# A change to a kernel

A Trainium2 kernel in raw Bass. Each change is traced through the code before it is run; then its result is given, and at the end why.

## The inputs

From the reference program:

~~~python
kernel_name = 'mk_macaron_d1_jaxref_r4_d8c627'
~~~

The reference program's inputs, by name, type and shape:

~~~text
L0_attn_resid: float32 [4, 1024, 512]
L0_attn_norm_w: float32 [512]
L0_attn_W_skip: float32 [512, 1024]
L0_attn_W_in: float32 [512, 1024]
L0_attn_conv_w: float32 [4, 1, 1024]
L0_attn_conv_b: float32 [1024]
L0_attn_W_delta_1: float32 [1024, 128]
L0_attn_W_delta_2: float32 [128, 1024]
L0_attn_b_delta_2: float32 [1024]
L0_attn_W_B: float32 [1024, 16]
L0_attn_W_C: float32 [1024, 16]
L0_attn_A_log: float32 [1024, 16]
L0_attn_W_D: float32 [1024]
L0_attn_W_out: float32 [1024, 512]
L0_ffn_W_up: float32 [2048, 512]
L0_ffn_W_gate: float32 [2048, 512]
L0_ffn_W_down: float32 [512, 2048]
~~~

## The kernel

This version passes the check below. Parts that the changes do not touch are left out, as marked.

~~~python
import numpy as np
import concourse.bass as bass
from concourse import mybir
from contextlib import ExitStack
P = 128
D, E, F, N, DD = 512, 1024, 2048, 16, 128
B, L = 4, 1024
TAPS = 4
TOK = B * L
CH = 256
TB = CH // P
NCH = TOK // CH
CPB = L // CH
DB, EB, FB = D // P, E // P, F // P
HE = EB // 2
CONV_STEPS = 2 + (TAPS - 1) * HE
STEPS = 2 * N
PAIRS = FB // 2
XSLOTS = 4
# ... lines 20 to 23 left out
PARTS = {"OM": EB, "DN1": FB, "DN2": FB, "SK_0": HE, "SK_1": HE, "IN_0": HE, "IN_1": HE}
PLANES = 4
BBS = STEPS // PLANES
SLOTS = [
    ["D2_1", "T1", ("OM", 0, 1)],
    ["YT_1", "BB_1", ("OM", 1, 3)],
    ["UG1_0", ("OM", 3, 4)],
# ... lines 31 to 50 stand in the diff
    ["UG2_3"],
    ["UG2_4"],
    ["BB_7", "UG2_5"],
# ... lines 54 to 72 stand in the diff
        if _lo == 0:
# ... lines 74 to 84 stand in the diff
def job_no(ph, i, name):
    p = PAIR_OF[name]
    size = {f: len(JOBS[f, p]) for f in PHASES}
    before = JOBS[ph, p].index(name)
    if ph != "fill":
        before += size["fill"]
    if ph == "loop":
        before = before + size["first"] - size["loop"] + size["loop"] * i
# ... lines 93 to 98 stand in the diff
    if ph == "first":
        return 1
    return 2 * i + (kind - 1) if ph == "loop" else (2 * NCH - 2 if ph == "last" else 2 * NCH - 1)
def ln_run(ph, i, kind):
    if ph in ("fill", "first"):
        return {"fill": 0, "first": 2}[ph] + {"1": 0, "p": 1, "n": 2}[kind]
    if ph == "loop":
        return 3 * i + {"1": 1, "2": 2, "p": 3, "n": 4}[kind]
    return 3 * NCH - 1 + (0 if ph == "last" else 1)
def rstd_run(ph, i, kind):
    if ph in ("fill", "first"):
# ... lines 110 to 113 left out
def need(eng, sem, value):
    if isinstance(value, int) and value <= 0:
        return
    eng.wait_ge(sem, value)
def macaron_kernel(nc, resid, norm_w, W_skip, W_in, conv_w, conv_b, W_delta_1, W_delta_2, b_delta_2, W_B, W_C,
                   A_log, W_D, W_out, W_up, W_gate, W_down, out):
    f32, f16, f8, i32 = mybir.dt.float32, mybir.dt.float16, mybir.dt.float8e4, mybir.dt.int32
# ... lines 121 to 126 left out
    with ctx:
        def sb(name, shape, dt=f32, where=ctx):
            return where.enter_context(nc.sbuf_tensor(name, shape, dt))
# ... lines 130 to 139 left out
        a_neg = sb("a_neg", [P, EB, N])
# ... lines 141 to 148 left out
        ident = sb("ident", [P, P])
# ... lines 150 to 161 left out
        down_sc = sb("down_sc", [P, 1])
        xs = sb("xs", [P, XSLOTS, TB, D])
        carry = sb("carry", [P, STEPS * HE])
# ... lines 165 to 179 left out
        hl = sb("hl", [P, FB, CH], f16)
        xrT = sb("xrT", [P, DB, CH])
        tmp = sb("tmp", [P, HE * CH])
        tmp_h = tmp[:, :].rearrange("p (e t) -> p e t", e=HE)
        xr = tmp[:, :].rearrange("p (t d) -> p t d", t=TB)
        xc = sb("xc", [P, EB, CH])
        xw = sb("xw", [P, HE, CH])
        gz = sb("gz", [P, EB, CH])
        d1 = sb("d1", [P, CH])
# ... lines 189 to 199 stand in the diff
        x_loaded, out_stored = sem("x_loaded"), sem("out_stored")
        raw_loaded = [sem(f"raw_loaded{m}") for m in range(3)]
        vec_loaded, alog_loaded = sem("vec_loaded"), sem("alog_loaded")
        win_loaded, wsk_loaded, wout_loaded = sem("win_loaded"), sem("wsk_loaded"), sem("wout_loaded")
        wd1_loaded, wd2_loaded, wbc_loaded = sem("wd1_loaded"), sem("wd2_loaded"), sem("wbc_loaded")
# ... lines 205 to 211 left out
        pair_ready = [sem(f"pair_ready{p}") for p in range(NPAIR)]
        pair_used = [sem(f"pair_used{p}") for p in range(NPAIR)]
        ub_ready, abar_ready = sem("ub_ready"), sem("abar_ready")
        scanned, hT_ready = sem("scanned"), sem("hT_ready")
        y_added = [sem("y_added0"), sem("y_added1")]
        carry_saved, c_copied = sem("carry_saved"), sem("c_copied")
# ... lines 218 to 231 left out
        def phases(eng, run):
            run("fill", -1)
            run("first", 0)
            with eng.Fori(1, NCH - 1) as i:
                run("loop", i)
            run("last", NCH - 1)
            run("drain", NCH)
        def at_slot(names, lag):
# ... lines 240 to 246 stand in the diff
            sp.dma_start(vrow[0:DB, :], norm_w.rearrange("(r p) -> r p", p=P)).then_inc(vec_loaded, 16)
            o = DB
            sp.dma_start(vrow[o:o + TAPS * EB, :], conv_w.rearrange("k o (r p) -> (k o r) p", p=P)).then_inc(vec_loaded, 16)
            o += TAPS * EB
            for v in (conv_b, b_delta_2, W_D):
                sp.dma_start(vrow[o:o + EB, :], v.rearrange("(r p) -> r p", p=P)).then_inc(vec_loaded, 16)
                o += EB
# ... lines 254 to 260 left out
            sp.dma_start(a_neg[:, :, :], A_log.rearrange("(e p) n -> p e n", p=P)).then_inc(alog_loaded, 16)
# ... lines 262 to 273 left out
            def store(ph, i):
                pr, before = job_no(ph, i, "DN2")
                sp.wait_ge(pair_used[pr], before + 1)
# ... lines 277 to 282 left out
            def run(ph, i):
# ... lines 284 to 295 left out
                if ph in ("loop", "last", "drain"):
# ... lines 297 to 300 left out
        def _(pool):
            def go():
                pool.sem_inc(pool_go, 1)
            pl = nc.gpsimd
            pl.memset(ident[:, :], 0.0).then_inc(const_zero, 1)
            pl.memset(ident16[:, :], 0.0).then_inc(const_zero, 1)
# ... lines 307 to 316 left out
            pl.tensor_scalar(a_neg[:, :, :], a_neg[:, :, :], -1.0, None, ALU.mult).then_inc(a_done, 1)
            pool.wait_ge(vec_step, 2)
            pool.wait_ge(q_saved, NQ * QB)
            pl.memset(abar[:, :, :, 0], 0.0).then_inc(abar_zero, 1)
            pool.wait_ge(dve_const, B + 3)
            def u_times_b(ph, i, s):
                S, half, n = STEPS * i + s, s // N, s % N
                if s % PLANES == 0 and s:
# ... lines 325 to 337 stand in the diff
                pr, before = job_no(ph, i, "BB_0")
                need(pool, pair_used[pr], before + 1)
                go()
            def rstd(ph, i, kind):
                r = rstd_run(ph, i, kind)
                need(pool, ln_moments, TB * ln_run(ph, i, kind) + TB)
                pl.tensor_tensor(rt[:, 0, :], mv[:, :, 1], eps_c[:, :], ALU.add).then_inc(rstd_step, 1)
                need(pool, rstd_step, 3 * r + 1)
                pl.tensor_tensor(rt[:, 1, :], rt[:, 0, :], mhalf_c[:, :], ALU.pow).then_inc(rstd_step, 1)
                need(pool, rstd_step, 3 * r + 2)
                pl.tensor_tensor(rt[:, 2, :], rt[:, 1, :], scale_c[:, :], ALU.mult).then_inc(rstd_step, 1)
            def rms(ph, i):
                k = i + 1
                need(pool, ln_moments, TB * ln_run(ph, i, "p") + TB)
                pl.tensor_tensor(rt[:, 0, :], mv[:, :, 1], eps_c[:, :], ALU.add).then_inc(rms_step, 1)
                need(pool, rms_step, 6 * k + 1)
                pl.tensor_tensor(rt[:, 1, :], rt[:, 0, :], mhalf_c[:, :], ALU.pow).then_inc(rms_step, 1)
                need(pool, rms_step, 6 * k + 2)
                pl.tensor_tensor(rt[:, 3, :], rt[:, 1, :], rt[:, 1, :], ALU.mult).then_inc(rms_step, 1)
                need(pool, rms_step, 6 * k + 3)
                pl.tensor_tensor(rt[:, 4, :], rt[:, 3, :], mv[:, :, 1], ALU.mult).then_inc(rms_step, 1)
                need(pool, rms_step, 6 * k + 4)
                pl.tensor_tensor(rt[:, 3, :], rt[:, 4, :], eps_c[:, :], ALU.add).then_inc(rms_step, 1)
                need(pool, rms_step, 6 * k + 5)
                pl.tensor_tensor(rt[:, 5, :], rt[:, 3, :], mhalf_c[:, :], ALU.pow).then_inc(rms_step, 1)
            def x12(ph, i):
                k = i + 1
                need(pool, xn_ready, TB * ln_run(ph, i, "p") + TB)
                go()
                slot = k % XSLOTS
                pl.tensor_tensor(xs[:, slot, :, :], xs[:, slot, :, :], xn[:, :, :], ALU.add).then_inc(x12_ready, 1)
            def hidden_low(ph, i, kind, p):
                g = PAIRS * ffn_run(ph, i, kind) + p
# ... lines 371 to 380 stand in the diff
                need(pool, xc_ready, 2 * i + 2)
# ... lines 382 to 412 stand in the diff
        @block.scalar
        def _(sc):
            ac = nc.scalar
            junk = ps[:, 0:4, :].rearrange("p a b -> p (a b)")
            for m in range(3):
                sc.wait_ge(raw_loaded[m], 16)
                for q in range(4):
                    if 4 * m + q:
                        sc.wait_ge(abs_ready, 4 * m + q)
                    ac.activation(junk, wraw[m][:, q * F:(q + 1) * F], ACT.Abs,
                                  accum_out=asum[:, m, q:q + 1]).then_inc(abs_ready, 1)
            sc.wait_ge(alog_loaded, 16)
            ac.activation(a_neg[:, :, :], a_neg[:, :, :], ACT.Exp).then_inc(a_exp, 1)
            def save_q(hb):
                m, part = hb // 2, hb % 2
                for b in range(QB):
                    sc.wait_ge(qt_ready, QB * hb + b + 1)
# ... lines 430 to 439 left out
            sc.wait_ge(vec_step, 2)
            sc.wait_ge(a_done, 1)
            sc.wait_ge(abar_zero, 1)
            sc.wait_ge(q_saved, NQ * QB)
            def exps(ph, i, s):
# ... lines 445 to 454 stand in the diff
                need(sc, pair_ready[pr], before + 1)
                return pr, pair[pr]
            def flat(pp):
                return pp.rearrange("p a b -> p (a b)")
            def x_high(ph, i, kind):
                pr, pp = ready(ph, i, f"T{kind}")
                ac.activation(xh[:, :, :].rearrange("p d t -> p (d t)"), flat(pp), ACT.Copy).then_inc(xh_ready, 1)
            def tanh_up(ph, i, kind, p):
                g = PAIRS * ffn_run(ph, i, kind) + p
                need(sc, hl_ready, g - 1)
                pr, pp = ready(ph, i, f"UG{kind}_{p}")
                ac.activation(act[:, p % 2, :], pp[:, 0, :], ACT.Tanh, scale=tanh_sc[:, 0:1]).then_inc(tanh_ready, 1)
            def hidden_high(ph, i, kind, p):
                pr, before = job_no(ph, i, f"UG{kind}_{p}")
# ... lines 469 to 471 left out
            def x_norm_T(ph, i):
                pr, pp = ready(ph, i, "Tp")
                for d in range(DB):
                    ins = ac.activation(xrT[:, d, :], flat(pp)[:, d * CH:(d + 1) * CH], ACT.Copy, scale=nw[:, d:d + 1])
                ins.then_inc(pair_used[pr], 1)
            def conv_in(ph, i, half):
                need(sc, conv_step, CONV_STEPS * (2 * (i + 1) + half))
                need(sc, x12_ready, i + 2)
                pr, pp = ready(ph, i, f"IN_{half}")
                ac.activation(cin[:, :, TAPS - 1:], flat(pp).rearrange("p (e t) -> p e t", e=HE), ACT.Copy)
                if half == 0:
                    need(sc, z_ready, 2 * i + 1)
                else:
                    need(sc, xw_ready, i + 1)
                for e in range(HE):
                    b = half * HE + e
                    w = cw[:, (TAPS - 1) * EB + b:(TAPS - 1) * EB + b + 1]
                    ins = ac.activation(xc[:, b, :], flat(pp)[:, e * CH:(e + 1) * CH], ACT.Identity, scale=w, bias=cb[:, b:b + 1])
                ins.then_inc(pair_used[pr], 1)
            def conv_tanh(i, half):
                c = i + 1
                need(sc, conv_step, CONV_STEPS * (2 * c + half + 1))
                need(sc, xc_ready, 2 * c + half)
                ac.activation(tmp_h, xc[:, half * HE:(half + 1) * HE, :], ACT.Tanh).then_inc(ctanh_ready, 1)
            def delta_rank(ph, i):
                pr, pp = ready(ph, i, "D1")
                ac.activation(d1[:, :], pp[:, 0, 0:CH], ACT.Copy).then_inc(pair_used[pr], 1)
            def b_and_c(ph, i):
                need(sc, c_copied, i + 1)
# ... lines 501 to 515 stand in the diff
                ac.activation(tmp_h, tmp_h, ACT.Exp, scale=-1.0).then_inc(sp_step, 1)
                need(sc, sp_step, 3 * (2 * c + half) + 2)
                ac.activation(tmp_h, tmp_h, ACT.Ln, bias=1.0).then_inc(sp_step, 1)
            def planes(ph, i, q):
                c = i + 1 if q == 0 else i
                need(sc, ub_ready, STEPS * c + PLANES * (q - 1))
                pr, pp = ready(ph, i, f"BB_{q}")
                ac.activation(bb[:, q % 2, :, :].rearrange("p n t -> p (n t)"), flat(pp), ACT.Copy).then_inc(pair_used[pr], 1)
            def skip_tanh(ph, i, half):
                pr, pp = ready(ph, i, f"SK_{half}")
# ... lines 526 to 572 stand in the diff
            v = nc.vector
            def go():
                ve.sem_inc(dve_go, 1)
            v.memset(keep[:, :], -1).then_inc(dve_const, 1)
            ve.wait_ge(dve_const, 1)
            for b in range(B):
                v.memset(keep[:, b * CPB:b * CPB + 1], 0).then_inc(dve_const, 1)
            v.memset(carry[:, :], 0.0).then_inc(dve_const, 1)
# ... lines 581 to 585 left out
            v.tensor_scalar(vcol[:, DB:DB + (TAPS + 1) * EB], vcol[:, DB:DB + (TAPS + 1) * EB], 0.5, None,
                            ALU.mult).then_inc(vec_step, 1)
            for m in range(3):
# ... lines 589 to 591 left out
                v.tensor_scalar(wscale[:, m:m + 1], ps[:, 6, m:m + 1], 1.0 / (F * D), TEPS, ALU.mult,
                                ALU.add).then_inc(scale_step, 1)
                ve.wait_ge(scale_step, 3 * m + 1)
                v.tensor_scalar(thr[:, 0, m:m + 1], wscale[:, m:m + 1], 0.5, None, ALU.mult).then_inc(scale_step, 1)
                v.tensor_scalar(thr[:, 1, m:m + 1], wscale[:, m:m + 1], -0.5, None, ALU.mult).then_inc(scale_step, 1)
# ... lines 597 to 607 left out
            v.tensor_scalar(tanh_sc[:, :], wscale[:, 0:1], -0.5 / XN_SCALE, None, ALU.mult).then_inc(vec_step, 1)
            v.tensor_tensor(prod_sc[:, 0:1], wscale[:, 0:1], wscale[:, 1:2], ALU.mult).then_inc(scale_step, 1)
            ve.wait_ge(scale_step, 10)
            v.tensor_tensor(prod_sc[:, 1:2], prod_sc[:, 0:1], wscale[:, 2:3], ALU.mult).then_inc(scale_step, 1)
            ve.wait_ge(scale_step, 11)
            v.tensor_scalar(down_sc[:, :], prod_sc[:, 1:2], -0.5 * 0.5 / (HID_SCALE * XN_SCALE * XN_SCALE), None,
                            ALU.mult).then_inc(scale_step, 1)
# ... lines 615 to 617 left out
            def ready(ph, i, name):
                pr, before = job_no(ph, i, name)
                need(ve, pair_ready[pr], before + 1)
                return pr, pair[pr]
            def flat(pp):
                return pp.rearrange("p a b -> p (a b)")
            def start_chunk(i):
                need(ve, delta_ready, 2 * i + 1)
                for t in range(TB):
                    need(ve, y_added[t], STEPS * i)
                go()
                v.tensor_copy(ccur[:, :, :], bcn[:, :, N:2 * N]).then_inc(c_copied, 1)
            def scan_of(i, s):
# ... lines 631 to 651 stand in the diff
                    else:
                        need(ve, y_added[t], S)
                        ins = v.scalar_tensor_tensor(out=yy, in0=hT[:, t, :], scalar=cc, in1=yy, op0=ALU.mult, op1=ALU.add)
                    ins.then_inc(y_added[t], 1)
            def moments(ph, i, kind, slot):
                l = ln_run(ph, i, kind)
                go()
                for t in range(TB):
                    v.bn_stats(st[:, t, :], xs[:, slot, t, :]).then_inc(ln_stats, 1)
                need(ve, ln_stats, TB * l + TB)
                go()
                for t in range(TB):
                    v.bn_aggr(mv[:, t, :], st[:, t, :]).then_inc(ln_moments, 1)
            def normalise(ph, i, kind, slot):
# ... lines 666 to 672 left out
                for t in range(TB):
                    v.tensor_scalar(xn[:, t, :], xs[:, slot, t, :], mv[:, t, 0:1], rt[:, row, t:t + 1], ALU.subtract,
                                    ALU.mult).then_inc(xn_ready, 1)
# ... lines 676 to 680 left out
            def x_low(ph, i, kind):
                need(ve, xh_ready, ffn_run(ph, i, kind) + 1)
                pr, pp = ready(ph, i, f"T{kind}")
                v.tensor_tensor(xl[:, :, :].rearrange("p d t -> p (d t)"), flat(pp), xh[:, :, :].rearrange("p d t -> p (d t)"),
                                ALU.subtract).then_inc(pair_used[pr], 1)
            def hidden(ph, i, kind, p):
                g = PAIRS * ffn_run(ph, i, kind) + p
                need(ve, tanh_ready, g + 1)
                pr, pp = ready(ph, i, f"UG{kind}_{p}")
                a = act[:, p % 2, :]
                v.scalar_tensor_tensor(out=a, in0=a, scalar=1.0, in1=pp[:, 0, :], op0=ALU.add, op1=ALU.mult).then_inc(silu_ready, 1)
                need(ve, silu_ready, g + 1)
                v.scalar_tensor_tensor(out=a, in0=pp[:, 1, :], scalar=HID_SCALE, in1=a, op0=ALU.mult,
                                       op1=ALU.mult).then_inc(pair_used[pr], 1)
            def add_to_stream(ph, i, name, slot, factor):
                pr, pp = ready(ph, i, name)
                for t in range(TB):
                    xx = xs[:, slot, t, :]
                    ins = v.scalar_tensor_tensor(out=xx, in0=pp[:, t, :], scalar=factor, in1=xx, op0=ALU.mult, op1=ALU.add)
                ins.then_inc(pair_used[pr], 1)
                need(ve, pair_used[pr], job_no(ph, i, name)[1] + 1)
            def conv(ph, i, half, part):
                c = i + 1
                g = CONV_STEPS * (2 * c + half)
                pr, before = job_no(ph, i, f"IN_{half}")
                if part == 0:
# ... lines 707 to 715 left out
                    v.tensor_copy(hist[:, half, :, :], cin[:, :, CH:CH + TAPS - 1]).then_inc(conv_step, 1)
                g += 2 + part * (TAPS - 1) * HE // 2
                for tap in range(TAPS - 1):
                    for e in range(HE // 2):
# ... lines 720 to 722 left out
                        v.scalar_tensor_tensor(out=xc[:, b, :], in0=cin[:, part * HE // 2 + e, tap:tap + CH],
                                               scalar=cw[:, tap * EB + b:tap * EB + b + 1], in1=xc[:, b, :], op0=ALU.mult,
                                               op1=ALU.add).then_inc(conv_step, 1)
            def conv_silu(i, half):
# ... lines 727 to 729 left out
                v.scalar_tensor_tensor(out=xx, in0=tmp_h, scalar=1.0, in1=xx, op0=ALU.add, op1=ALU.mult).then_inc(xc_ready, 1)
            def softplus(c, half):
                need(ve, sp_step, 3 * (2 * c + half) + 3)
                dd = delta[:, half * HE:(half + 1) * HE, :]
                v.scalar_tensor_tensor(out=dd, in0=dd, scalar=0.0, in1=tmp_h, op0=ALU.max, op1=ALU.add).then_inc(delta_ready, 1)
            def skip_gate(ph, i, half):
                need(ve, gtanh_ready, 2 * i + half + 1)
                pr, pp = ready(ph, i, f"SK_{half}")
                gg = gz[:, half * HE:(half + 1) * HE, :].rearrange("p e t -> p (e t)")
                v.scalar_tensor_tensor(out=gg, in0=gg, scalar=1.0, in1=flat(pp), op0=ALU.add, op1=ALU.mult).then_inc(pair_used[pr], 1)
            def gated(ph, i, half):
                c = i if half == 0 else i - 1
                pr, pp = ready(ph, i, f"YT_{half}")
                hb = slice(half * HE, (half + 1) * HE)
                if half == 0:
                    yx = xc[:, hb, :]
                    for e in range(HE):
                        ins = v.scalar_tensor_tensor(out=yx[:, e, :], in0=yx[:, e, :], scalar=wd[:, e:e + 1],
                                                     in1=flat(pp)[:, e * CH:(e + 1) * CH], op0=ALU.mult, op1=ALU.add)
                else:
                    need(ve, xw_ready, i)
                    yx = xw[:, :, :]
                    ins = v.tensor_tensor(yx.rearrange("p e t -> p (e t)"), flat(pp), yx.rearrange("p e t -> p (e t)"), ALU.add)
                ins.then_inc(pair_used[pr], 1)
                need(ve, pair_used[pr], job_no(ph, i, f"YT_{half}")[1] + 1)
                v.tensor_tensor(gz[:, hb, :], yx, gz[:, hb, :], ALU.mult).then_inc(z_ready, 1)
            def run(ph, i):
# ... lines 757 to 809 stand in the diff
                    normalise(ph, i, "p", nslot)
                    rms_scaled(ph, i)
                if "T1" in has and s == NEXT_LN:
                    need(ve, x_loaded, 16 * (i + 3))
                    moments(ph, i, "n", (i + 2) % XSLOTS)
                if "T1" in has and s == NEXT_LN + 1:
                    need(ve, conv_step, CONV_STEPS * (2 * i + 4))
                    normalise(ph, i, "n", (i + 2) % XSLOTS)
# ... lines 818 to 822 left out
        def _(pe):
            te = nc.tensor
            pe.wait_ge(const_ready, 2)
            pe.wait_ge(vec_loaded, 16 * 5)
            te.transpose(ps[:, 7, 0:NV], vrow[:, :], ident[0:NV, 0:NV]).then_inc(vec_ready, 1)
            pe.wait_ge(vcol_ready, 1)
            for m in range(3):
# ... lines 830 to 832 left out
                te.matmul(ps[:, 6, m:m + 1], ones[:, :], asum1[:, m:m + 1], start=True, stop=True).then_inc(asums_ready, 1)
                for part in range(2):
# ... lines 835 to 839 left out
                    for b in range(QB):
                        bank = ps[:, 4 + b, :].bitcast(f16)
                        for j in range(8):
# ... lines 843 to 847 left out
                            ins = te.transpose(bank[:, j * P:(j + 1) * P], blk, ident16[:, :])
                        ins.then_inc(qt_ready, 1)
            pe.wait_ge(q_saved, NQ * QB)
            for sm, n in ((win_loaded, 1), (wd1_loaded, 1), (wbc_loaded, 2), (wd2_loaded, 1), (wsk_loaded, 1), (wout_loaded, 1)):
                pe.wait_ge(sm, 16 * n)
            def states_T(i, s):
                S = STEPS * i + s
                need(pe, scanned, S + 1)
# ... lines 856 to 862 stand in the diff
                if lo == 0:
                    need(pe, pair_used[pr], before)
                return pr, pair[pr]
            def flat(pp):
                return pp.rearrange("p a b -> p (a b)")
            def used(ph, i, name):
                pr, before = job_no(ph, i, name)
                need(pe, pair_used[pr], before + 1)
            def rows_T(ph, i, name, src):
# ... lines 872 to 876 left out
                ins.then_inc(pair_ready[pr], 1)
            def up_gate(ph, i, kind, p):
# ... lines 879 to 883 left out
                for b, w in enumerate((q_up, q_gate)):
                    for f in range(2):
                        col = (2 * p + f) * P
# ... lines 887 to 890 left out
                ins.then_inc(pair_ready[pr], 1)
            def down(ph, i, kind, lo, hi):
# ... lines 893 to 901 left out
                if hi == FB:
                    ins.then_inc(pair_ready[pr], 1)
            def project(ph, i, name, w, lo, hi):
                half = int(name[3])
                pr, pp = opened(ph, i, name, lo)
                for e in range(lo, hi):
                    col = (half * HE + e) * P
# ... lines 909 to 911 left out
                if hi == HE:
                    ins.then_inc(pair_ready[pr], 1)
            def delta_1(ph, i):
# ... lines 915 to 918 left out
                ins.then_inc(pair_ready[pr], 1)
            def b_and_c(ph, i):
                pr, pp = opened(ph, i, "BC")
                for t in range(TB):
                    for e in range(EB):
                        ins = te.matmul(pp[:, 0, t * 2 * N:(t + 1) * 2 * N], xc[:, e, t * P:(t + 1) * P], w_bc[:, e, :],
                                        start=(e == 0), stop=(e == EB - 1))
                ins.then_inc(pair_ready[pr], 1)
            def delta_2(ph, i, half):
# ... lines 928 to 930 left out
                for e in range(HE):
                    col = (half * HE + e) * P
                    ins = te.matmul(flat(pp)[:, e * CH:(e + 1) * CH], w_d2[:, col:col + P], d1[:, :], start=True, stop=True)
                ins.then_inc(pair_ready[pr], 1)
            def b_planes(ph, i, q):
# ... lines 936 to 938 left out
                for j in range(PLANES):
                    n = (PLANES * q + j) % N
                    for t in range(TB):
                        ins = te.transpose(flat(pp)[:, j * CH + t * P:j * CH + (t + 1) * P],
                                           bcn[:, t, n:n + 1].broadcast_to([P, P]), ident[:, :])
                ins.then_inc(pair_ready[pr], 1)
            def y_T(ph, i, half):
                c = i if half == 0 else i - 1
                for t in range(TB):
# ... lines 948 to 956 stand in the diff
                if lo == 0 or hi > HE:
                    need(pe, z_ready, 2 * i - 1 if hi <= HE else 2 * i)
                for t in range(TB):
                    for e in range(lo, hi):
                        ins = te.matmul(pp[:, t, :], gz[:, e, t * P:(t + 1) * P], w_out[:, e, :],
                                        start=(e == 0), stop=(e == EB - 1))
                if hi == EB:
                    ins.then_inc(pair_ready[pr], 1)
# ... lines 965 to 993 left out
            def run(ph, i):
                has = PHASES[ph]
                scan = "SK_0" in has
# ... lines 997 to 1006 left out
def kernel(**inputs):
# ... lines 1008 to 1013 left out
    for name in _INS:
        a = _np.ascontiguousarray(inputs[name])
        arrays[f"in_{name}_dram"] = a
        args.append(nc.dram_tensor(f"in_{name}_dram", a.shape, _mybir.dt.from_np(a.dtype), kind="ExternalInput").ap())
# ... lines 1018 to 1021 left out
~~~

## The check

Each version is built for the chip and then run in the instruction-level simulator with its race detector on. The run must end, and the outputs must be finite and agree with the reference within bounds. A version can fail by a data race, a semaphore race, a deadlock, NaN or inf, wrong values, a read of memory that it has not written, or a refusal by the build. The simulator fills memory that was never written with NaN and refuses most reads of bytes that still belong to an earlier tile.

## Change 1, to the kernel above

~~~diff
--- before.py
+++ after.py
@@ -31,20 +31,19 @@
     [("OM", 4, 7)],
     [("OM", 7, 8), "UG1_1"],
     ["BB_2", "UG1_2"],
-    ["UG1_3"],
-    ["UG1_4"],
-    ["UG1_5"],
+    ["UG1_3", ("SK_0", 0, 1)],
+    ["UG1_4", ("SK_0", 1, 2)],
+    ["UG1_5", ("SK_0", 2, 3)],
     ["BB_3", "UG1_6"],
-    ["UG1_7"],
+    ["UG1_7", ("SK_0", 3, 4)],
     [("DN1", 0, 6)],
     ["T2", ("DN1", 6, 11)],
     ["BB_4", ("DN1", 11, 16)],
-    [("SK_0", 0, 3)],
-    [("SK_0", 3, 4), ("SK_1", 0, 2)],
-    [("SK_1", 2, 4), "Tp"],
-    ["BB_5", "UG2_0"],
-    ["YT_0", ("IN_0", 0, 3)],
-    [("IN_0", 3, 4), "UG2_1"],
+    ["UG2_0", ("SK_1", 0, 1)],
+    [("SK_1", 1, 4)],
+    ["Tp", "BB_5", "UG2_1"],
+    ["YT_0", ("IN_0", 0, 2)],
+    [("IN_0", 2, 4)],
     ["UG2_2"],
     ["BB_6", ("IN_1", 0, 2)],
     [("IN_1", 2, 4)],
@@ -54,19 +53,23 @@
     ["D1", "BC"],
     ["UG2_6"],
     ["D2_0", "UG2_7"],
-    ["BB_0", ("DN2", 0, 5)],
-    [("DN2", 5, 11)],
-    [("DN2", 11, 16)],
+    [("DN2", 0, 4)],
+    ["BB_0", ("DN2", 4, 8)],
+    [("DN2", 8, 12)],
+    [("DN2", 12, 16)],
 ]
 SLOTS = [[j if isinstance(j, tuple) else (j, 0, 1) for j in jobs] for jobs in SLOTS]
 PREV = {"YT_1", "OM", "T2", "DN2"} | {f"UG2_{p}" for p in range(PAIRS)}
 THIS = {"D2_1", "SK_0", "SK_1", "YT_0"} | {f"BB_{q}" for q in range(1, BBS)}
 NEXT = {"T1", "DN1", "Tp", "IN_0", "IN_1", "D1", "BC", "D2_0", "BB_0"} | {f"UG1_{p}" for p in range(PAIRS)}
 ORDER = []
-START_OF, SLOT_OF = {}, {}
+SLOT_OF = {}
+EARLY = set()
 PAIR_OF = {}
 NPAIR = 3
-NEXT_LN = 28
+AHEAD = 2
+RING = 3
+NEXT_LN = 26
 _owner, _end = [None] * NPAIR, [-NPAIR + p for p in range(NPAIR)]
 for _s, _pieces in enumerate(SLOTS):
     for _name, _lo, _hi in _pieces:
@@ -74,11 +77,14 @@
             _p = min((p for p in range(NPAIR) if _owner[p] is None), key=lambda p: _end[p])
             assert _end[_p] < _s, (_name, "waits for the consumer of a job in its own slot")
             ORDER.append(_name)
-            START_OF[_name], PAIR_OF[_name], _owner[_p] = _s, _p, _name
+            PAIR_OF[_name], _owner[_p] = _p, _name
         if _hi == PARTS.get(_name, 1):
             SLOT_OF[_name] = _s
             _p = PAIR_OF[_name]
             _owner[_p], _end[_p] = None, _s
+            if _name != _pieces[-1][0]:
+                EARLY.add(_name)
+USE_OF = {n: SLOT_OF[n] + (n not in EARLY) for n in ORDER}
 assert set(ORDER) == PREV | THIS | NEXT and len(SLOTS) == STEPS
 PHASES = {"fill": NEXT, "first": THIS | NEXT, "loop": PREV | THIS | NEXT, "last": PREV | THIS, "drain": PREV}
 JOBS = {(ph, p): [n for n in ORDER if n in has and PAIR_OF[n] == p] for ph, has in PHASES.items() for p in range(NPAIR)}
@@ -93,6 +99,8 @@
     elif ph in ("last", "drain"):
         before += size["first"] + size["loop"] * (NCH - 2) + (size["last"] if ph == "drain" else 0)
     return p, before
+def ring_lag(s):
+    return RING if s >= STEPS % RING else STEPS % RING
 def ffn_run(ph, i, kind):
     if ph == "fill":
         return 0
@@ -189,11 +197,11 @@
         bcn = sb("bcn", [P, TB, 2 * N])
         ccur = sb("ccur", [P, TB, N])
         delta = sb("delta", [P, EB, CH])
-        u = sb("u", [P, EB, CH])
+        u = sb("u", [P, HE, CH])
         bb = sb("bb", [P, 2, PLANES, CH])
-        abar = sb("abar", [P, 2, HE, 1 + CH])
-        h = sb("h", [P, 2, HE, 1 + CH])
-        y = sb("y", [P, TB, E])
+        abar = sb("abar", [P, RING, HE, 1 + CH])
+        h = sb("h", [P, RING, HE, 1 + CH])
+        y = sb("y", [P, TB, HE * P])
         ps = ctx.enter_context(nc.psum_tensor("ps", [P, 8, 512], f32))
         hT = ps[:, 0:2, :]
         pair = [ps[:, 2 + 2 * p:4 + 2 * p, :] for p in range(NPAIR)]
@@ -240,7 +248,7 @@
             table = {}
             for name in ORDER:
                 if name in names:
-                    table.setdefault(SLOT_OF[name] + lag, []).append(name)
+                    table.setdefault(USE_OF[name] + lag, []).append(name)
             return table
         @block.sync
         def _(sp):
@@ -325,13 +333,15 @@
                     pr, before = job_no(ph, i, f"BB_{s // PLANES}")
                     need(pool, pair_used[pr], before + 1)
                 if n == 0:
+                    u_of(i, half, S)
                     need(pool, u_ready, 2 * i + half + 1)
-                need(pool, hT_ready, 2 * S - 2)
-                if ph != "last" or s < 2:
-                    need(pool, carry_saved, S - 1)
+                used = S - ring_lag(s)
+                need(pool, hT_ready, 2 * used + 2)
+                if ph != "last" or s < ring_lag(s):
+                    need(pool, carry_saved, used + 1)
                 go()
-                pl.tensor_copy(h[:, s % 2, :, 0], carry[:, HE * s:HE * (s + 1)])
-                pl.tensor_tensor(h[:, s % 2, :, 1:], u[:, half * HE:(half + 1) * HE, :],
+                pl.tensor_copy(h[:, s % RING, :, 0], carry[:, HE * s:HE * (s + 1)])
+                pl.tensor_tensor(h[:, s % RING, :, 1:], u[:, :, :],
                                  bb[:, (s // PLANES) % 2, s % PLANES:s % PLANES + 1, :].broadcast_to([P, HE, CH]),
                                  ALU.mult).then_inc(ub_ready, 1)
             def planes_0(ph, i):
@@ -371,10 +381,12 @@
                 need(pool, hh_ready, g + 1)
                 pl.tensor_tensor(hl[:, 2 * p:2 * p + 2, :], act[:, p % 2, :].rearrange("q (f t) -> q f t", f=2),
                                  hh[:, 2 * p:2 * p + 2, :], ALU.subtract).then_inc(hl_ready, 1)
-            def u_of(c, half):
+            def u_of(c, half, S):
+                need(pool, ub_ready, S)
                 need(pool, delta_ready, 2 * c + half + 1)
                 need(pool, xc_ready, 2 * c + half + 1)
-                pl.tensor_tensor(u[:, half * HE:(half + 1) * HE, :], delta[:, half * HE:(half + 1) * HE, :],
+                go()
+                pl.tensor_tensor(u[:, :, :], delta[:, half * HE:(half + 1) * HE, :],
                                  xc[:, half * HE:(half + 1) * HE, :], ALU.mult).then_inc(u_ready, 1)
             def x_times_d(i):
                 need(pool, z_ready, 2 * i)
@@ -382,31 +394,27 @@
                 go()
                 pl.tensor_tensor(xw[:, :, :], xc[:, HE:, :], wd[:, HE:].unsqueeze(2).broadcast_to([P, HE, CH]),
                                  ALU.mult).then_inc(xw_ready, 1)
-            hl_at = at_slot([f"UG{k}_{p}" for k in (1, 2) for p in range(PAIRS)], 2)
+            hl_at = at_slot([f"UG{k}_{p}" for k in (1, 2) for p in range(PAIRS)], 1)
             def run(ph, i):
                 has = PHASES[ph]
                 scan = "SK_0" in has
                 for s in range(STEPS + 2):
                     if scan and s < STEPS:
                         u_times_b(ph, i, s)
-                    if s == SLOT_OF["D2_1"] + 2 and scan:
-                        u_of(i, 1)
-                    if s == SLOT_OF["OM"] + 1 and "OM" in has:
+                    if s == USE_OF["OM"] and "OM" in has:
                         rstd(ph, i, "2")
                     for name in hl_at.get(s, ()):
                         if name in has:
                             hidden_low(ph, i, int(name[2]), int(name[4]))
-                    if s == SLOT_OF["DN1"] + 1 and "DN1" in has:
+                    if s == USE_OF["DN1"] and "DN1" in has:
                         rms(ph, i)
-                    if s == SLOT_OF["DN1"] + 2 and "DN1" in has:
+                    if s == USE_OF["DN1"] + 1 and "DN1" in has:
                         x12(ph, i)
-                    if s == SLOT_OF["YT_1"] + 3 and scan:
+                    if s == USE_OF["YT_1"] + 2 and scan:
                         x_times_d(i)
                     if s == NEXT_LN and "T1" in has:
                         rstd(ph, i, "n")
-                    if s == SLOT_OF["D2_0"] + 2 and "D2_0" in has:
-                        u_of(i + 1, 0)
-                    if s == SLOT_OF["BB_0"] + 2 and "BB_0" in has:
+                    if s == USE_OF["BB_0"] + 1 and "BB_0" in has:
                         planes_0(ph, i)
             rstd("fill", -1, "1")
             phases(pool, run)
@@ -445,10 +453,10 @@
                 S, half, n = STEPS * i + s, s // N, s % N
                 if n == 0:
                     need(sc, delta_ready, 2 * i + half + 1)
-                need(sc, scanned, S - 1)
+                need(sc, scanned, S - ring_lag(s) + 1)
                 for e in range(HE):
                     k = half * HE + e
-                    ins = ac.activation(abar[:, s % 2, e, 1:], delta[:, k, :], ACT.Exp, scale=a_neg[:, k, n:n + 1])
+                    ins = ac.activation(abar[:, s % RING, e, 1:], delta[:, k, :], ACT.Exp, scale=a_neg[:, k, n:n + 1])
                 ins.then_inc(abar_ready, 1)
             def ready(ph, i, name):
                 pr, before = job_no(ph, i, name)
@@ -501,15 +509,16 @@
                 pr, pp = ready(ph, i, "BC")
                 ac.activation(bcn[:, :, :], pp[:, 0, 0:TB * 2 * N].rearrange("p (t n) -> p t n", t=TB),
                               ACT.Copy).then_inc(pair_used[pr], 1)
-            def softplus(ph, i, half):
-                c = i + 1 if half == 0 else i
-                g = 4 * (2 * c + half)
+            def softplus_in(ph, i, half):
                 pr, pp = ready(ph, i, f"D2_{half}")
                 for e in range(HE):
                     b = half * HE + e
                     ins = ac.activation(delta[:, b, :], flat(pp)[:, e * CH:(e + 1) * CH], ACT.Identity, bias=b2[:, b:b + 1])
                 ins.then_inc(pair_used[pr], 1)
-                need(sc, pair_used[pr], job_no(ph, i, f"D2_{half}")[1] + 1)
+            def softplus_log(ph, i, half):
+                c = i + 1 if half == 0 else i
+                pr, before = job_no(ph, i, f"D2_{half}")
+                need(sc, pair_used[pr], before + 1)
                 v = delta[:, half * HE:(half + 1) * HE, :]
                 ac.activation(tmp_h, v, ACT.Abs).then_inc(sp_step, 1)
                 need(sc, sp_step, 3 * (2 * c + half) + 1)
@@ -526,47 +535,49 @@
                 ac.activation(gz[:, half * HE:(half + 1) * HE, :].rearrange("p e t -> p (e t)"), flat(pp), ACT.Tanh,
                               scale=0.5).then_inc(gtanh_ready, 1)
             ug = [f"UG{k}_{p}" for k in (1, 2) for p in range(PAIRS)]
-            hh_at = at_slot(ug, 2)
+            hh_at = at_slot(ug, 1)
             def run(ph, i):
                 has = PHASES[ph]
                 scan = "SK_0" in has
-                def after(name, lag, s):
-                    return name in has and s == SLOT_OF[name] + lag
+                def evacuate(name):
+                    if name[:2] == "UG":
+                        tanh_up(ph, i, int(name[2]), int(name[4]))
+                    elif name in ("T1", "T2"):
+                        x_high(ph, i, int(name[1]))
+                    elif name == "Tp":
+                        x_norm_T(ph, i)
+                    elif name[:2] == "IN":
+                        conv_in(ph, i, int(name[3]))
+                    elif name == "D1":
+                        delta_rank(ph, i)
+                    elif name == "BC":
+                        b_and_c(ph, i)
+                    elif name[:2] == "SK":
+                        skip_tanh(ph, i, int(name[3]))
+                    elif name[:2] == "BB":
+                        planes(ph, i, int(name[3]))
+                    elif name[:2] == "D2":
+                        softplus_in(ph, i, int(name[3]))
                 if scan:
-                    exps(ph, i, 0)
+                    for s in range(AHEAD):
+                        exps(ph, i, s)
                 for s in range(STEPS + 3):
-                    if scan and s + 1 < STEPS:
-                        exps(ph, i, s + 1)
+                    if scan and s + AHEAD < STEPS:
+                        exps(ph, i, s + AHEAD)
                     for name in ORDER:
-                        if not after(name, 1, s):
-                            continue
-                        if name[:2] == "UG":
-                            tanh_up(ph, i, int(name[2]), int(name[4]))
-                        elif name in ("T1", "T2"):
-                            x_high(ph, i, int(name[1]))
-                        elif name == "Tp":
-                            x_norm_T(ph, i)
-                        elif name[:2] == "IN":
-                            conv_in(ph, i, int(name[3]))
-                        elif name == "D1":
-                            delta_rank(ph, i)
-                        elif name[:2] == "SK":
-                            skip_tanh(ph, i, int(name[3]))
-                    for name in ORDER:
-                        if not after(name, 1, s):
-                            continue
-                        if name == "BC":
-                            b_and_c(ph, i)
-                        elif name[:2] == "D2":
-                            softplus(ph, i, int(name[3]))
-                        elif name[:2] == "BB":
-                            planes(ph, i, int(name[3]))
+                        if name in has and SLOT_OF[name] == s - 1 and name not in EARLY:
+                            evacuate(name)
                     for name in hh_at.get(s, ()):
                         if name in has:
                             hidden_high(ph, i, int(name[2]), int(name[4]))
                     for half in range(2):
-                        if after(f"IN_{half}", 3, s):
+                        if f"D2_{half}" in has and s == USE_OF[f"D2_{half}"] + 1:
+                            softplus_log(ph, i, half)
+                        if f"IN_{half}" in has and s == USE_OF[f"IN_{half}"] + 2:
                             conv_tanh(i, half)
+                    for name in ORDER:
+                        if name in has and SLOT_OF[name] == s and name in EARLY:
+                            evacuate(name)
             phases(sc, run)
         @block.vector
         def _(ve):
@@ -631,21 +642,24 @@
                 S = STEPS * i + s
                 need(ve, abar_ready, S + 1)
                 need(ve, ub_ready, S + 1)
-                hh_s = h[:, s % 2, :, :].rearrange("p e t -> p (e t)")
-                v.tensor_tensor_scan(hh_s, abar[:, s % 2, :, :].rearrange("p e t -> p (e t)"), hh_s, 0.0, ALU.mult,
+                hh_s = h[:, s % RING, :, :].rearrange("p e t -> p (e t)")
+                v.tensor_tensor_scan(hh_s, abar[:, s % RING, :, :].rearrange("p e t -> p (e t)"), hh_s, 0.0, ALU.mult,
                                      ALU.add).then_inc(scanned, 1)
             def save_carry(i, s):
                 need(ve, scanned, STEPS * i + s + 1)
                 nxt = keep[:, i + 1:i + 2] if isinstance(i, int) else keep[:, bass.ds(i + 1, 1)]
-                v.tensor_tensor(carry[:, HE * s:HE * (s + 1)].bitcast(i32), h[:, s % 2, :, CH].bitcast(i32),
+                v.tensor_tensor(carry[:, HE * s:HE * (s + 1)].bitcast(i32), h[:, s % RING, :, CH].bitcast(i32),
                                 nxt.broadcast_to([P, HE]), ALU.bitwise_and).then_inc(carry_saved, 1)
-            def y_add(i, s):
+            def y_add(ph, i, s):
                 S, half, n = STEPS * i + s, s // N, s % N
                 if s == 0:
                     need(ve, c_copied, i + 1)
+                if n == 0 and (half == 1 or ph == "loop" or ph == "last"):
+                    pr, before = job_no(ph, i, f"YT_{1 - half}")
+                    need(ve, pair_ready[pr], before + 1)
                 for t in range(TB):
                     need(ve, hT_ready, 2 * S + t + 1)
-                    yy = y[:, t, half * HE * P:(half + 1) * HE * P]
+                    yy = y[:, t, :]
                     cc = ccur[:, t, n:n + 1]
                     if n == 0:
                         ins = v.tensor_scalar(yy, hT[:, t, :], cc, None, ALU.mult)
@@ -757,53 +771,60 @@
                 scan = "SK_0" in PHASES[ph]
                 if scan:
                     start_chunk(i)
+                    scan_of(i, 0)
                 for s in range(STEPS + 3):
-                    if scan and s < STEPS:
-                        scan_of(i, s)
-                    if scan and ph != "last" and 1 <= s <= STEPS:
-                        save_carry(i, s - 1)
+                    if scan and s + 1 < STEPS:
+                        scan_of(i, s + 1)
+                    if scan and s < STEPS and ph != "last":
+                        save_carry(i, s)
+                    for name in ORDER:
+                        if name in PHASES[ph] and SLOT_OF[name] == s - 1 and name not in EARLY:
+                            use(ph, i, name)
+                    if scan and 1 <= s <= STEPS:
+                        y_add(ph, i, s - 1)
                     background(ph, i, s)
-                    if scan and 1 <= s <= STEPS:
-                        y_add(i, s - 1)
+                    for name in ORDER:
+                        if name in PHASES[ph] and SLOT_OF[name] == s and name in EARLY:
+                            use(ph, i, name)
+            def use(ph, i, name):
+                nslot = (i + 1) % XSLOTS
+                pslot = (i - 1) % XSLOTS
+                if name[:2] == "UG":
+                    hidden(ph, i, int(name[2]), int(name[4]))
+                elif name in ("T1", "T2"):
+                    x_low(ph, i, int(name[1]))
+                elif name == "OM":
+                    add_to_stream(ph, i, "OM", pslot, 0.5)
+                    moments(ph, i, "2", pslot)
+                elif name == "DN1":
+                    add_to_stream(ph, i, "DN1", nslot, down_sc[:, 0:1])
+                    moments(ph, i, "p", nslot)
+                elif name == "DN2":
+                    add_to_stream(ph, i, "DN2", pslot, down_sc[:, 0:1])
+                elif name[:2] == "SK":
+                    skip_gate(ph, i, int(name[3]))
+                elif name[:2] == "YT":
+                    gated(ph, i, int(name[3]))
             def background(ph, i, s):
                 has = PHASES[ph]
                 nslot = (i + 1) % XSLOTS
                 pslot = (i - 1) % XSLOTS
                 def after(name, lag):
-                    return name in has and s == SLOT_OF[name] + lag
-                for name in ORDER:
-                    if not after(name, 1):
-                        continue
-                    if name[:2] == "UG":
-                        hidden(ph, i, int(name[2]), int(name[4]))
-                    elif name in ("T1", "T2"):
-                        x_low(ph, i, int(name[1]))
-                    elif name == "OM":
-                        add_to_stream(ph, i, "OM", pslot, 0.5)
-                        moments(ph, i, "2", pslot)
-                    elif name == "DN1":
-                        add_to_stream(ph, i, "DN1", nslot, down_sc[:, 0:1])
-                        moments(ph, i, "p", nslot)
-                    elif name == "DN2":
-                        add_to_stream(ph, i, "DN2", pslot, down_sc[:, 0:1])
-                    elif name[:2] == "IN":
-                        conv(ph, i, int(name[3]), 0)
-                    elif name[:2] == "SK":
-                        skip_gate(ph, i, int(name[3]))
-                    elif name[:2] == "YT":
-                        gated(ph, i, int(name[3]))
+                    return name in has and s == USE_OF[name] + lag
                 for half in range(2):
+                    if after(f"IN_{half}", 0):
+                        conv(ph, i, half, 0)
+                    if after(f"IN_{half}", 1):
+                        conv(ph, i, half, 1)
                     if after(f"IN_{half}", 2):
-                        conv(ph, i, half, 1)
-                    if after(f"IN_{half}", 3):
                         conv_silu(i, half)
-                    if after(f"D2_{half}", 2):
+                    if after(f"D2_{half}", 1):
                         softplus(i + 1 if half == 0 else i, half)
-                if after("OM", 2):
+                if after("OM", 1):
                     if "Tp" in has:
                         need(ve, x12_ready, i + 1)
                     normalise(ph, i, "2", pslot)
-                if after("DN1", 2):
+                if after("DN1", 1):
                     if "T2" in has:
                         pr, before = job_no(ph, i, "T2")
                         need(ve, pair_ready[pr], before + 1)
@@ -856,7 +877,7 @@
                 for t in range(TB):
                     need(pe, y_added[t], S)
                     for e in range(HE):
-                        ins = te.transpose(hT[:, t, e * P:(e + 1) * P], h[:, s % 2, e, 1 + t * P:1 + (t + 1) * P], ident[:, :])
+                        ins = te.transpose(hT[:, t, e * P:(e + 1) * P], h[:, s % RING, e, 1 + t * P:1 + (t + 1) * P], ident[:, :])
                     ins.then_inc(hT_ready, 1)
             def opened(ph, i, name, lo=0):
                 pr, before = job_no(ph, i, name)
@@ -948,9 +969,9 @@
                     need(pe, y_added[t], STEPS * c + N * (half + 1))
                 pr, pp = opened(ph, i, f"YT_{half}")
                 for e in range(HE):
-                    col = (half * HE + e) * P
                     for t in range(TB):
-                        ins = te.transpose(flat(pp)[:, e * CH + t * P:e * CH + (t + 1) * P], y[:, t, col:col + P], ident[:, :])
+                        ins = te.transpose(flat(pp)[:, e * CH + t * P:e * CH + (t + 1) * P], y[:, t, e * P:(e + 1) * P],
+                                           ident[:, :])
                 ins.then_inc(pair_ready[pr], 1)
             def out_proj(ph, i, lo, hi):
                 pr, pp = opened(ph, i, "OM", lo)
~~~

### Trace

1. Inventory in diff order.
- `SLOTS` is rearranged, with SK, UG2_0 and DN2 moved. `EARLY`, `USE_OF`, `AHEAD`, `RING` and `NEXT_LN = 26` are added.
- `ring_lag` is new.
- `u` and `y` shrink to one half. `abar` and `h` grow to three slots.
- `at_slot` uses `USE_OF`.
- Pool: the ring waits in `u_times_b`, `u_of` moved inside it, and `rstd`, `rms`, `x12`, `x_times_d` and `planes_0` placed by `USE_OF`.
- Scalar: `exps` runs two ahead, `softplus` is split, and early evacuations go to the end of a trip.
- Vector: scans run one step ahead, `use` is separate from `background`, and `y_add` gets a YT wait.
- PE: `h[:, s % RING...]`, and `y` columns without the half.

2. Slots counted: 0 holds D2_1/T1/OM, 4 holds `("OM", 7, 8), "UG1_1"`, 10 ends SK_0, 13 ends DN1, 15 ends SK_1, 17 has YT_0, 21 ends IN_1, 27 has D2_0/UG2_7, and 28 to 31 hold DN2. The total is 32 = `STEPS`, and each UG name occurs once.

3. Pairs, run by hand. Slot 0: D2_1→0, T1→1, OM→2. Slot 1: YT_1→0, BB_1→1. Slot 4: UG1_1→1. Slot 6: UG1_3→2, SK_0→0. Slot 11: DN1→2. Slot 14: UG2_0→0, SK_1→1. Slot 16: Tp→2, BB_5→0, UG2_1→1. Slot 17: YT_0→0, IN_0→1. Slot 25: D1→0, BC→1. Slot 27: D2_0→0, UG2_7→1. Slot 28: DN2→2. Slot 29: BB_0→0. Each time the chosen pair ended in an earlier slot, so the assert holds.

4. Is the ring lag right at the chunk edge? s=0 uses slot 0, last used by step 30 (30%3=0), lag 2. s=1 uses slot 1, last used by step 31, lag 2. s=2 uses slot 2, last used by step 29, lag 3. `RING if s >= STEPS % RING else STEPS % RING` gives 2, 2, 3. The pool wait `2 * used + 2` covers both transposes, and `carry_saved, used + 1` covers the carry read. For `abar`, `scanned, S - ring_lag(s) + 1` covers the last reader.

5. Space per partition: `u` -4096, `y` -4096, `abar` +4112, `h` +4112, net +32 bytes. The full total cannot be formed, but the growth is tiny. `memset(abar[:, :, :, 0])` writes the zero column of all three slots.

6. Is the half-size `u` overwritten too soon? `u_of` waits `ub_ready, S`, which every earlier reader has incremented, and the consumer waits `u_ready, 2i+half+1`. Ordered.

7. Is `act[:, p % 2, :]` safe under the new order? UG1_3 runs at the end of ACT trip 6 and needs low parts 0 and 1. The high part of UG1_1 is issued in trip 6 before it (USE 5, lag 1). UG1_4 at the end of trip 7 needs the low part of UG1_2, whose high part is issued earlier in trip 7. This path has no cycle.

8. Half-size `y`: `y_add` at n=0 waits for `pair_ready` of the other half's YT, so PE has read `y` before the overwrite. A suspicion remains: `states_T(i, 17)` needs `y_added` 32i+17, which now needs YT_0 of slot 17. Whether PE issues YT_0 before that transpose depends on PE's `run`, which is left out. It stays open.

9. Now Pool against Vector. In trip s, Vector first issues `scan_of(i, s + 1)`, which waits `ub_ready, S + 1` for step s+1, that is 32i+s+2. Pool's trip s still issues only `u_times_b(ph, i, s)`, so ub_ready is 32i+s+1 afterwards. Can Pool wait in trip s for something that Vector issues later in its own trip s?

10. Phase "first", i=0, DN1. It ends in slot 13 as that slot's last piece, so it is not EARLY and `USE_OF["DN1"]` = 14. Vector trip 14 is:
- `scan_of(0, 15)`: wait ub_ready ≥ 16;
- later, `use(..., "DN1")`, hence `moments(ph, i, "p", nslot)`, which increments `ln_moments`.

Pool trip 14 is:
- `u_times_b(first, 0, 14)`: ub_ready becomes 15;
- `if s == USE_OF["DN1"]`: `rms`, whose first wait is `ln_moments, TB * ln_run + TB` with `ln_run("first", 0, "p")` = 3, so 8.

Before this, Vector has run moments 0, 1 and 2 ("1", "p", "n" of the fill), so ln_moments is 6.

11. Does another instruction release either side? The only shown increment of `ub_ready` is the one in `u_times_b`. The one reaching 16 is Pool trip 15, behind the blocked `rms`. The moments that bring 8 lie behind Vector's blocked scan. A wait halts its own instruction stream, and the Trainium skill's overview page gives each engine its own stream, synchronised only through semaphores. Pool waits for Vector and Vector waits for Pool, with 15 < 16 and 6 < 8 for ever.

12. Could the fill escape this? There `scan` is false, so Vector has no scan wait and `rms` completes. The cycle therefore begins in "first".

13. The same shape recurs. OM finishes in slot 4 before UG1_1, so it is EARLY with USE 4. Vector's moments come at the end of trip 4, after `scan_of(i, 5)`, while Pool's `rstd` "2" sits in trip 4 before `u_times_b(5)`. `x12` in Pool trip 15 waits for `xn_ready` from Vector trip 15, behind `scan_of(i, 16)`. `rstd` "n" at trip 26 waits for moments behind `scan_of(i, 27)`. In the old code Vector scanned step s in trip s, which Pool had already produced before these waits.

14. `hidden_low` keeps a lag of one, so Pool has issued step s+1 before waiting for Vector's trip s. That place closes.

15. Weighing: ring, `u`, `act` and pair reuse are ordered, and the PE order around YT is unseen. The cycle of steps 10 and 11 depends on no timing and comes in the first scanned chunk, before any output is stored from it. The forecast is a deadlock between Pool's `rms` wait on `ln_moments` and Vector's look-ahead scan wait on `ub_ready`.

Verdict before the run: it deadlocks (chance of passing: 3 in 100).

### Result

The version deadlocked.

~~~text
DeadlockException: Deadlock detected!
simulate(): machine quiescent with 59 timeline(s) still parked — deadlock:
  core 0 I-107: parked on SemWait { wait: SyncWait { sync_type: semaphore, id: 135, ant_name: Some("pair_used2"), wait_mode: sem_ge_reg, wait_value: None, wait_reg: Some("SP_tmp_104") }, receive_overhead_ns: 0 }
  core 0 I-1491: parked on SemWait { wait: SyncWait { sync_type: semaphore, id: 138, ant_name: Some("scanned"), wait_mode: sem_ge_imm, wait_value: Some(16), wait_reg: None }, receive_overhead_ns: 8 }
  core 0 I-2861: parked on SemWait { wait: SyncWait { sync_type: semaphore, id: 136, ant_name: Some("ub_ready"), wait_mode: sem_ge_imm, wait_value: Some(16), wait_reg: None }, receive_overhead_ns: 7 }
[cut]
~~~

## Trying a fix

Steps 9 to 13 found it. I-2861 is Vector's `scan_of(0, 15)` waiting for `ub_ready` 16; I-1491, on `scanned` 16, is downstream. The cut message omits Pool's `rms` wait. Pool must issue `u_times_b` one step ahead, which also covers OM, `x12` and `rstd` "n".

~~~diff
--- before.py
+++ after.py
@@ -399,7 +399,9 @@
                 has = PHASES[ph]
                 scan = "SK_0" in has
+                if scan:
+                    u_times_b(ph, i, 0)
                 for s in range(STEPS + 2):
-                    if scan and s < STEPS:
-                        u_times_b(ph, i, s)
+                    if scan and s + 1 < STEPS:
+                        u_times_b(ph, i, s + 1)
                     if s == USE_OF["OM"] and "OM" in has:
                         rstd(ph, i, "2")
~~~

Pool's trip 14 now produces step 15 before `rms` waits, so Vector's scan and moments can proceed. Step s+1 waits for transposes and carries of step s-2, or an earlier chunk, and each BB is evacuated before it is needed. Counts and space stay the same. The remaining risk is step 8: if PE issues `states_T` of step 17 before YT_0, or of step 1 before YT_1, the half-size `y` deadlocks. Chance of passing: 77 in 100.

The patched version passed the check.

The pass confirms the cure: Pool now issues each step before the waits that Vector's look-ahead scan stood behind, in the OM, `x12` and NEXT_LN places too. No wait was added and no part of the change is given up. The risk about the left-out PE order around YT did not show as a deadlock. The patched version was not run on a chip.

## Why change 1 failed

The deciding rule comes from the code and the Trainium skill's overview page: each engine runs its own stream in order and meets the others only through semaphores. Before the change Vector scanned step s in its trip s, and Pool had issued that step at the head of its own trip, ahead of its waits on Vector's moments. A chip would hang too (not run).

The trace in hindsight. The forecast was right, by the real cause; steps 9 to 11 decided it, and they hold. One step is false. Step 4 says "s=2 uses slot 2, last used by step 29, lag 3": step 29 lies 5 steps back (32 + 2 − 29). `ring_lag(2)` returns 3, so the wait names step 31, which covers step 29 and is stricter than needed. Step 8 rested on the left-out PE order around YT; the patched version keeps that code and passed, so the simulator finds no cycle there. The further cycles in step 13 share the cause, and the patched version lacks them, since Pool has issued step s + 1 before those waits.

To carry over. When a consumer engine is moved ahead of its trip, check that the producer issues each step before any of its own waits on results that the consumer issues after its wait for that step. Compare semaphore values for one such trip by hand.
